# A change to a kernel

A Trainium2 kernel in raw Bass. Each change is traced through the code before it is run; then its result is given, and at the end why.

## The inputs

From the reference program:

~~~python
kernel_name = 'mk_adaln_ffn_d2_seqx_r8_c5d1bc'
~~~

The reference program's inputs, by name, type and shape:

~~~text
x: float32 [64, 32, 512]
cond_128: float32 [64, 128]
fside_S_0: float32 [32]
L0_cond_W0: float32 [128, 128]
L0_cond_b0: float32 [128]
L0_cond_W1: float32 [128, 128]
L0_cond_b1: float32 [128]
L0_cond_W2: float32 [128, 8]
L0_cond_b2: float32 [8]
L0_cond_weight: float32 [8, 32, 32, 1]
L0_cond_bias_k: float32 [8, 32]
L0_ffn_gate_w: float32 [8, 512]
L0_ffn_base_w: float32 [512, 512]
L0_ffn_base_b: float32 [512]
L0_ffn_lora_A: float32 [8, 16, 512]
L0_ffn_lora_B: float32 [8, 512, 16]
L1_cond_weight: float32 [32, 8, 9]
L1_cond_c_weight: float32 [32, 128]
L1_ffn_router_w: float32 [4, 512]
L1_ffn_A: float32 [4, 16, 512]
L1_ffn_B: float32 [4, 512, 16]
~~~

## The kernel

This version passes the check below. Parts that the changes do not touch are left out, as marked.

~~~python
from contextlib import ExitStack
import concourse.bass as bass
from concourse import mybir
F32 = mybir.dt.float32
F32R = mybir.dt.float32r
ALU = mybir.AluOpType
ACT = mybir.ActivationFunctionType
AX_X = mybir.AxisListType.X
def two_layer_mixer(nc: bass.Bass, x, cond, fside, W0, b0, W1, b1, W2, b2, mix_w, mix_b,
                    gate_w, base_w, base_b, lora_A, lora_B, conv_w, ctx_w, router_w, A1, B1, out):
    P = 128
    NB, C, D = x.shape
    TT = NB * C // P
    BT = P // C
    TG = 4
    G = TT // TG
    DC = D // P
    CD = cond.shape[1]
    K0 = W2.shape[1]
    E0, R, _ = lora_A.shape
    ER0 = E0 * R
    LG = ER0 + E0
    E1 = router_w.shape[0]
    ER1 = E1 * R
    PJ = ER1 + E1
    CI, TAPS = conv_w.shape[1:]
    PAD = TAPS // 2
    TA = 5
    TB = TAPS - TA
# ... lines 30 to 34 left out
    with ExitStack() as ctx:
        def sb(name, shape, dt=F32):
            return ctx.enter_context(nc.sbuf_tensor(name, shape, dt))
        def sem(name):
            return ctx.enter_context(nc.semaphore(name))
        ident = sb("ident", [P, P])
# ... lines 41 to 54 left out
        mixw_s = x1[0:K0, 0:C * C // D, :].rearrange("k t d -> k (t d)")
# ... lines 56 to 77 left out
        att3 = sb("att3", [NB, 3, 32])
        att3T = sb("att3T", [P, NB], F32R)
        attT = sb("attT", [K0, NB])
        mixT = sb("mixT", [P, TT, P])
# ... lines 82 to 86 left out
        pj_sum = sb("pj_sum", [P, PJ])
# ... lines 88 to 112 left out
        mixw3 = zh[:, :, :, :].rearrange("p t k e -> p (t k e)")[:, 0:C * C]
# ... lines 114 to 117 left out
        def gate_tiles(n, e):
            return dict(top=sb(f"top{n}", [P, TG]), above=sb(f"above{n}", [P, TG, e, 2, e]),
                        eq=sb(f"eq{n}", [P, TG, e, e]), rank=sb(f"rank{n}", [P, TG, e]),
                        dif=sb(f"dif{n}", [P, TG, e]), ex=sb(f"ex{n}", [P, TG, e]),
                        kept=sb(f"kept{n}", [P, TG, e]), tot=sb(f"tot{n}", [P, TG]),
                        inv=sb(f"inv{n}", [P, TG]), w=sb(f"w{n}", [P, TG, e]))
        gate0 = gate_tiles(0, E0)
        gate1 = gate_tiles(1, E1)
        ps = ctx.enter_context(nc.psum_tensor("ps", [P, 8, 512], F32))
        TP0, TP1, ZA, ZB, PR, Y = 0, 1, 2, 3, 4, 5
        MISC = 3
# ... lines 129 to 131 left out
        in_cond, in_w0, in_b0, in_w1, in_b1, in_w2, in_b2, in_mixw, in_mixb = (
            sem(f"in_{n}") for n in ("cond", "w0", "b0", "w1", "b1", "w2", "b2", "mixw", "mixb"))
# ... lines 134 to 139 left out
        att_max, att_exp, att_inv, att_ok, att3_zero, attT_mm, att3_hi, att3_ok, attT_ok = (
            sem(n) for n in ("att_max", "att_exp", "att_inv", "att_ok", "att3_zero", "attT_mm",
                             "att3_hi", "att3_ok", "attT_ok"))
        mixw3_zero, mixw3_hi, mixw3_ok, warm_ok, lgT_mm, lg_ok = (
            sem(n) for n in ("mixw3_zero", "mixw3_hi", "mixw3_ok", "warm_ok", "lgT_mm", "lg_ok"))
        mixb_mm, mixb_ok, ctx_mm, ctx_ok, mixw_mm, mixw_a, mixw_v = (
            sem(n) for n in ("mixb_mm", "mixb_ok", "ctx_mm", "ctx_ok", "mixw_mm", "mixw_a", "mixw_v"))
        sum_mm, sum_ok, mix_zero, tap_ok, pad_ok = (
            sem(n) for n in ("sum_mm", "sum_ok", "mix_zero", "tap_ok", "pad_ok"))
        inner_ok = sem("inner_ok")
        prep_mm, prep_hi, prep_ok = sem("prep_mm"), sem("prep_hi"), sem("prep_ok")
        c0_mm, c0_full, c0_hi, c0_lo, lg_mm, lg_out = (
            sem(n) for n in ("c0_mm", "c0_full", "c0_hi", "c0_lo", "lg_mm", "lg_out"))
# ... lines 153 to 162 left out
        def lg_unit(c0):
            moves = []
            for n, c in enumerate((c0, c0 + 1)):
                moves.append((n * LG, la_s[:, c * P:(c + 1) * P]))
                moves.append((n * LG + ER0, gw_s[:, c * P:(c + 1) * P]))
            return dict(need=[(in_lg, 32)], moves=moves, n=2 * LG,
                        full=lgT[:, c0:c0 + 2, :].rearrange("p c e -> p (c e)"))
        def base_unit(c):
            return dict(need=[(in_base, 16)], n=D, hi=base_h[:, c, :], lo=base_l[:, c, :],
                        moves=[(o * P, base_s[:, o, c * P:(c + 1) * P]) for o in range(DC)])
        def ctxw_unit():
            return dict(need=[(in_ctx, 16)], moves=[(0, ctxw_s[:, :])], full=ctxwT[:, :], n=P)
        def lb_unit():
            return dict(need=[(inner_ok, 1)], n=D, hi=lb_h[:, :], lo=lb_l[:, :], spread=DC,
                        moves=[(o * P, lb_s[:, o, :, :].rearrange("p e r -> p (e r)")) for o in range(DC)])
        def pj_unit(c, k0, k1):
            return dict(need=[(in_a1, 32), (pad_ok, 1)], n=(k1 - k0) * PJ,
                        hi=pj_h[:, c, k0:k1, :].rearrange("p k e -> p (k e)"),
                        lo=pj_l[:, c, k0:k1, :].rearrange("p k e -> p (k e)"),
                        moves=[((k - k0) * PJ, a1_s[:, c * P + 2 * PAD - k:c * P + 2 * PAD - k + P])
                               for k in range(k0, k1)])
        def tap_unit(k0, k1):
            return dict(need=[(tap_ok, TAPS)], n=(k1 - k0) * P,
                        hi=tap_h[:, k0:k1, :].rearrange("p k e -> p (k e)"),
                        lo=tap_l[:, k0:k1, :].rearrange("p k e -> p (k e)"),
                        moves=[((k - k0) * P, tapm[:, k, :]) for k in range(k0, k1)])
        def b1e_unit():
            return dict(need=[(inner_ok, 3)], n=D, hi=b1e_h[:, :], lo=b1e_l[:, :], spread=DC,
                        moves=[(o * P, b1e_s[:, o, :, :, :].rearrange("p a e r -> p (a e r)"))
                               for o in range(DC)])
        lg_units = [lg_unit(0), lg_unit(2)]
        for u, bank in zip(lg_units, (TP0, ZA)):
            u["bank"], u["src"] = bank, ps[:, bank, 0:u["n"]]
        units = [base_unit(c) for c in range(DC)] + [ctxw_unit(), lb_unit()]
        units += [pj_unit(c, *k) for c in range(DC) for k in ((0, TA), (TA, TAPS))]
        units += [tap_unit(k, k + 3) for k in range(0, TAPS, 3)] + [b1e_unit()]
        N1 = len(units)
        PREP_BANKS = (TP1, ZA, Y, Y + 1, Y + 2)
        for n, u in enumerate(units):
            u["bank"] = PREP_BANKS[n % len(PREP_BANKS)]
            before = [m for m in range(n) if units[m]["bank"] == u["bank"]]
            u["after"] = before[-1] + 1 if before else 0
            u["his"] = sum("hi" in v for v in units[:n + 1])
            u["src"] = ps[:, u["bank"], 0:u["n"]]
            if "spread" in u:
                u["src"] = u["src"].rearrange("p (o q) -> p q o", o=u["spread"])
                u["hi"], u["lo"] = (v.rearrange("p (q o) -> p q o", o=u["spread"]) for v in (u["hi"], u["lo"]))
        NBASE, NCTX, NPJ = DC, DC + 1, DC + 2 + 2 * DC
        late = list(range(N1))
        late.insert(late.index(NPJ) + 1, "pj_sum")
        late.insert(late.index(NCTX) + 2, "ctx")
        late.insert(late.index(NBASE) + 1, "base_sum")
        shares = [late[len(late) * t // TG:len(late) * (t + 1) // TG] for t in range(TG)]
        def copy_mix_blocks(copy, quads):
            for q in quads:
                for j in range(BT):
                    src = ps[q * C:(q + 1) * C, PR, :].rearrange("p (m n) -> p m n", n=NB)[:, :, j:NB:BT]
                    last = copy(mixT[j * C:(j + 1) * C, :, j * C + q:(j + 1) * C:BT], src.rearrange("p m n -> p n m"))
            return last
        def mw_half(where, half, a):
            rows = slice(half * ER1, (half + 1) * ER1)
            if where is ps:
                return ps[rows, TP1, 0:TG // 2 * P].rearrange("p (q n) -> p q n", n=P)
            return mwT[rows, :].rearrange("p (q a n) -> p q a n", a=2, n=P)[:, :, a, :]
        block = ctx.enter_context(nc.Block())
        @block.sync
        def _(sp):
            def load_x(g, t):
                sp.dma_start(xr[:, t, :], x_h[g, t]).then_inc(x_in[t], 16)
            def refill(g):
                for t in range(TG):
                    sp.wait_ge(c0_mm, TG * (g - 1) + t + 1)
                    sp.wait_ge(xb_ok, TG * (g - 1) + t + 1)
                    load_x(g, t)
            def store(g):
                for t in range(TG):
                    sp.wait_ge(out_ok, TG * (g + 1) + t + 1)
                    sp.dma_start(out_h[g, t], outb[:, t, :]).then_inc(out_done[t], 16)
            sp.dma_start(cond_s[:, :], cond).then_inc(in_cond, 16)
            sp.dma_start(w0_s[:, :], W0).then_inc(in_w0, 16)
            sp.dma_start(b0_s[:, :], b0.rearrange("(p a) -> p a", a=1)).then_inc(in_b0, 16)
            sp.dma_start(w1_s[:, :], W1).then_inc(in_w1, 16)
            sp.dma_start(mixw_s[:, :], mix_w.rearrange("k o i a -> k (o i a)")).then_inc(in_mixw, 16)
            sp.dma_start(b1_s[:, :], b1.rearrange("(p a) -> p a", a=1)).then_inc(in_b1, 16)
            sp.dma_start(w2_s[:, :], W2).then_inc(in_w2, 16)
            sp.dma_start(b2_s[:, :], b2.rearrange("(a k) -> a k", a=1)).then_inc(in_b2, 16)
            sp.dma_start(la_s[:, :], lora_A.rearrange("e r d -> (e r) d")).then_inc(in_lg, 16)
            sp.dma_start(gw_s[:, :], gate_w).then_inc(in_lg, 16)
            load_x(0, 0)
            sp.dma_start(mixb_s[:, :, :], mix_b.unsqueeze(1).to_broadcast([K0, BT, C])).then_inc(in_mixb, 16)
            sp.dma_start(base_s[:, :, :], base_w.rearrange("(o p) d -> p o d", p=P)).then_inc(in_base, 16)
            load_x(0, 1)
            sp.dma_start(ctxw_s[:, :], ctx_w.partition_broadcast(BT)).then_inc(in_ctx, 16)
            load_x(0, 2)
            sp.dma_start(lb_in, lora_B.rearrange("e (p o) r -> p e (o r)", p=P)).then_inc(in_lb, 16)
            load_x(0, 3)
            sp.dma_start(a1_s[0:ER1, PAD:PAD + D], A1.rearrange("e r d -> (e r) d")).then_inc(in_a1, 16)
            sp.dma_start(a1_s[ER1:PJ, PAD:PAD + D], router_w).then_inc(in_a1, 16)
            sp.dma_start(conv_s[:, :, :], conv_w.partition_broadcast(BT)).then_inc(in_conv, 16)
            sp.dma_start(fside_s[:, :], fside.rearrange("(p a) -> p a", a=1).partition_broadcast(BT)).then_inc(in_fside, 16)
            sp.dma_start(b1e_in, B1.rearrange("e (p o) r -> p e (o r)", p=P)).then_inc(in_b1e, 16)
            for t in range(TG):
                sp.sem_inc(out_done[t], 16)
            refill(1)
            with nc.sync.Fori(1, G - 1) as i:
                refill(i + 1)
                store(i - 1)
            store(G - 2)
            store(G - 1)
            for t in range(TG):
                sp.wait_ge(out_done[t], 16 * (G + 1))
        @block.gpsimd
        def _(pool):
            nc.gpsimd.memset(warm[:, :], 0.0).then_inc(warm_ok, 1)
            nc.gpsimd.memset(ident[:, :], 0.0).then_inc(const_step, 1)
            pool.wait_ge(const_step, 1)
            nc.gpsimd.affine_select(out=ident[:, :], in_=ident[:, :], compare_op=ALU.not_equal, fill=1.0,
                                    base=0, pattern=[[-1, P]], channel_multiplier=1).then_inc(consts, 1)
            nc.gpsimd.memset(ones[:, :], 1.0).then_inc(consts, 1)
            nc.gpsimd.memset(mixw3.bitcast(F32), 0.0).then_inc(mixw3_zero, 1)
            nc.gpsimd.memset(att3[:, :, :], 0.0).then_inc(att3_zero, 1)
            nc.gpsimd.memset(mixT[:, :, :], 0.0).then_inc(mix_zero, 1)
            nc.gpsimd.memset(ones_r[:, :].bitcast(F32), 1.0).then_inc(consts, 1)
            nc.gpsimd.memset(lower[:, :, :], 1.0).then_inc(const_step, 1)
# ... lines 287 to 309 left out
            for n in range(2):
                nc.gpsimd.tensor_copy(b1e_s[:, :, n, :, :],
                                      b1e_in.rearrange("p e (o r) -> p o e r", r=R)).then_inc(inner_ok, 1)
            def bias_x(i, t, l1):
                pool.wait_ge(x_in[t], 16 * (i + 1))
                if l1:
                    pool.wait_ge(x1_ok, TG * (i - 1) + t + 1)
                nc.gpsimd.tensor_tensor(xb[:, t, :], xr[:, t, :], baseb_s[:, :], ALU.add).then_inc(xb_step, 1)
                pool.wait_ge(bias_ok, TG * i + t + 1)
                pool.wait_ge(xb_step, TG * i + t + 1)
                nc.gpsimd.tensor_tensor(xb[:, t, :], xb[:, t, :], xb_b[:, :], ALU.add).then_inc(xb_ok, 1)
            def context(p, after):
                if after:
                    pool.wait_ge(pj_ok, p)
                nc.gpsimd.tensor_tensor(pj_ctx[:, :, :], pj_sum[:, :].unsqueeze(1).to_broadcast([P, TG, PJ]),
                                        ctxbias[:, bass.ds(TG * p, TG)].unsqueeze(2).to_broadcast([P, TG, PJ]),
                                        ALU.mult).then_inc(pj_ctx_ok, 1)
            pool.wait_ge(in_baseb, 16)
            for t in range(TG):
                bias_x(0, t, False)
            pool.wait_ge(sum_ok, 3)
            pool.wait_ge(ctx_ok, 1)
            context(0, False)
            with nc.gpsimd.Fori(1, G) as i:
                for t in range(TG):
# ... lines 335 to 337 left out
        def _(act):
            def prep(n):
                u = units[n]
                if "hi" in u:
                    act.wait_ge(prep_mm, n + 1)
                    nc.scalar.activation(u["hi"], u["src"], ACT.Copy).then_inc(prep_hi, 1)
            act.wait_ge(warm_ok, 1)
            nc.scalar.activation(warm[:, :], warm[:, :], ACT.Gelu)
            act.wait_ge(in_b0, 16)
            act.wait_ge(h1_mm, 1)
            nc.scalar.activation(h1T[:, :], ps[:, MISC, 0:NB], ACT.Gelu, bias=b0_s[:, :]).then_inc(h1_ok, 1)
            act.wait_ge(in_b1, 16)
            act.wait_ge(h2_mm, 1)
            nc.scalar.activation(h2T[:, :], ps[:, MISC, 0:NB], ACT.Gelu, bias=b1_s[:, :]).then_inc(h2_ok, 1)
            act.wait_ge(att_max, 1)
            nc.scalar.activation(att_e[:, :], ps[0:NB, Y, 0:K0], ACT.Exp, bias=att_m[:, :],
                                 accum_out=att_s[:, :]).then_inc(att_exp, 1)
            for n, u in enumerate(lg_units):
                act.wait_ge(lgT_mm, n + 1)
                nc.scalar.activation(u["full"], u["src"], ACT.Copy).then_inc(lg_ok, 1)
            act.wait_ge(mixw_mm, 1)
            act.wait_ge(mix_zero, 1)
            copy_mix_blocks(nc.scalar.copy, (0, 1)).then_inc(mixw_a, 1)
            act.wait_ge(sum_mm, 1)
            nc.scalar.activation(lg_sum[:, :], ps[:, MISC, 0:LG], ACT.Copy).then_inc(sum_ok, 1)
            def late_step(n):
                if n == "base_sum":
                    act.wait_ge(sum_mm, 2)
                    nc.scalar.activation(base_sum[:, :], ps[:, MISC, 0:D], ACT.Copy).then_inc(sum_ok, 1)
                elif n == "pj_sum":
                    act.wait_ge(sum_mm, 3)
                    nc.scalar.activation(pj_sum[:, :], ps[:, MISC, 0:PJ], ACT.Copy).then_inc(sum_ok, 1)
                elif n != "ctx":
                    prep(n)
            def bias_term(i, t, first):
                if not first:
                    act.wait_ge(xb_ok, TG * i + t)
                nc.scalar.activation(xb_b[:, :], base_sum[:, :], ACT.Copy,
                                     scale=mixbias[:, bass.ds(TG * i + t, 1)]).then_inc(bias_ok, 1)
            def keep_x1(i, t):
                act.wait_ge(out_ok, TG * (i - 1) + t + 1)
                act.wait_ge(x1_ok, TG * (i - 1) + t + 1)
                nc.scalar.activation(x1p[:, t, :], x1[:, t, :], ACT.Copy).then_inc(x1p_ok, 1)
            def phase1(i, l0, l1, shares=None):
                p = i - 1
                for t in range(TG):
                    if l0:
                        act.wait_ge(c0_mm, TG * i + t + 1)
                        nc.scalar.activation(c0f[:, t, :], ps[:, TP0, :], ACT.Copy).then_inc(c0_full, 1)
                    for n in (shares[t] if shares else ()):
                        late_step(n)
                    if l1:
                        if t + 1 < TG:
                            act.wait_ge(x1T_mm, TG * p + t + 2)
                            nc.scalar.activation(x1Th[:, (t + 1) % 2, :], ps[:, TP1, :], ACT.Copy).then_inc(x1T_hi, 1)
                        act.wait_ge(za_mm, TG * p + t + 1)
                        nc.scalar.activation(zh[:, t, 0:TA, :].rearrange("p k e -> p (k e)"),
                                             ps[:, ZA, 0:TA * PJ], ACT.Copy).then_inc(za_hi, 1)
                        act.wait_ge(zb_mm, TG * p + t + 1)
                        nc.scalar.activation(zh[:, t, TA:TAPS, :].rearrange("p k e -> p (k e)"),
                                             ps[:, ZB, 0:TB * PJ], ACT.Copy).then_inc(zb_hi, 1)
                        keep_x1(i, t)
                        if l0:
                            bias_term(i, t, False)
                if shares:
                    act.wait_ge(mixb_ok, 1)
                    for t in range(TG):
                        bias_term(0, t, t == 0)
            def phase2(i, l0, l1):
                if l0:
                    act.wait_ge(dif0_ok, i + 1)
                    nc.scalar.activation(gate0["ex"][:, :, :], gate0["dif"][:, :, :], ACT.Exp).then_inc(ex0_ok, 1)
                if l1:
                    act.wait_ge(dif1_ok, i)
                    nc.scalar.activation(gate1["ex"][:, :, :], gate1["dif"][:, :, :], ACT.Exp).then_inc(ex1_ok, 1)
                if l0:
                    act.wait_ge(lwT_mm, i + 1)
                    nc.scalar.activation(lwTh[:, :], ps[:, TP0, :], ACT.Copy).then_inc(lwT_hi, 1)
                if l1:
                    act.wait_ge(mwT_mm, i)
                    for a in range(2):
                        nc.scalar.activation(mw_half(mwT, 0, a), mw_half(ps, a, a), ACT.Copy).then_inc(mwT_hi, 1)
                if l0:
                    act.wait_ge(x1T_mm, TG * i + 1)
                    nc.scalar.activation(x1Th[:, 0, :], ps[:, TP1, :], ACT.Copy).then_inc(x1T_hi, 1)
            phase1(0, True, False, shares)
            phase2(0, True, False)
            with nc.scalar.Fori(1, G) as i:
                phase1(i, True, True)
                phase2(i, True, True)
            phase1(G, False, True)
            phase2(G, False, True)
        @block.vector
        def _(dve):
            def prep(n):
                u = units[n]
                if "hi" in u:
                    dve.wait_ge(prep_hi, u["his"])
                    nc.vector.tensor_tensor(u["lo"], u["src"], u["hi"].bitcast(F32), ALU.subtract).then_inc(prep_ok, 1)
                else:
                    dve.wait_ge(prep_mm, n + 1)
                    nc.vector.tensor_copy(u["full"], u["src"]).then_inc(prep_ok, 1)
            dve.wait_ge(condT_mm, 1)
            nc.vector.tensor_copy(condT[:, :], ps[:, MISC, 0:NB]).then_inc(condT_ok, 1)
            dve.wait_ge(in_mixw, 16)
            dve.wait_ge(mixw3_zero, 1)
            for n in range(2):
                nc.vector.tensor_copy(mixw3[32 * n:32 * n + K0, :], mixw_s).then_inc(mixw3_hi, 1)
            dve.wait_ge(att_mm, 1)
            nc.vector.reduce_max(att_m[:, :], ps[0:NB, Y, 0:K0], AX_X, negate=True).then_inc(att_max, 1)
            dve.wait_ge(att_exp, 1)
            nc.vector.reciprocal(att_r[:, :], att_s[:, :]).then_inc(att_inv, 1)
            dve.wait_ge(att_inv, 1)
            dve.wait_ge(att3_zero, 1)
            nc.vector.tensor_scalar(att3[:, :, 0:K0], att_e[:, :].unsqueeze(1).to_broadcast([NB, 3, K0]),
                                    att_r[:, 0:1], None, ALU.mult).then_inc(att_ok, 1)
            dve.wait_ge(mixw3_hi, 1)
            nc.vector.tensor_tensor(mixw3[64:64 + K0, :], mixw_s, mixw3[0:K0, :].bitcast(F32),
                                    ALU.subtract).then_inc(mixw3_ok, 1)
            dve.wait_ge(attT_mm, 1)
            nc.vector.tensor_copy(att3T[0:64 + K0, :], ps[0:64 + K0, MISC, 0:NB]).then_inc(att3_hi, 1)
            dve.wait_ge(att3_hi, 1)
            nc.vector.tensor_tensor(att3T[32:32 + K0, :], ps[32:32 + K0, MISC, 0:NB],
                                    att3T[32:32 + K0, :].bitcast(F32), ALU.subtract).then_inc(att3_ok, 1)
            nc.vector.tensor_copy(attT[:, :], ps[0:K0, MISC, 0:NB]).then_inc(attT_ok, 1)
            dve.wait_ge(mixw_mm, 1)
            dve.wait_ge(mix_zero, 1)
            copy_mix_blocks(nc.vector.tensor_copy, (2, 3)).then_inc(mixw_v, 1)
            dve.wait_ge(mixb_mm, 1)
            for j in range(BT):
                last = nc.vector.tensor_copy(mixbias[j * C:(j + 1) * C, :], ps[j * C:(j + 1) * C, Y + 1, j:NB:BT])
            last.then_inc(mixb_ok, 1)
            dve.wait_ge(consts, 4)
            dve.wait_ge(mixb_ok, 1)
            dve.wait_ge(sum_ok, 1)
            def gates(i, g, logits, e, scale, step_sem, dif_ok, ex_ok, n0, out_w):
                count = [0]
                def step(ins):
                    count[0] += 1
                    ins.then_inc(step_sem, 1)
                    dve.wait_ge(step_sem, n0 + count[0])
# ... lines 479 to 484 left out
                nc.vector.tensor_tensor(g["dif"][:, :, :], logits,
                                        g["top"][:, :].unsqueeze(2).to_broadcast([P, TG, e]),
                                        ALU.subtract).then_inc(dif_ok, 1)
                low = lower[:, 0:e, 0:e].unsqueeze(1).to_broadcast([P, TG, e, e])
                step(nc.vector.tensor_tensor(above[:, :, :, 1, :], g["eq"][:, :, :, :], low, ALU.mult))
# ... lines 490 to 499 left out
            GATE_STEPS = 7
            def minus_hi(lo, bank, hi):
                return nc.vector.tensor_tensor(lo, bank, hi.bitcast(F32), ALU.subtract)
            def late_step(n):
                if n == "ctx":
                    dve.wait_ge(ctx_mm, 1)
                    dve.wait_ge(in_fside, 16)
                    for j in range(BT):
                        rows = slice(j * C, (j + 1) * C)
                        last = nc.vector.tensor_scalar(ctxbias[rows, :], ps[rows, MISC, j:NB:BT],
                                                       fside_s[rows, 0:1], None, ALU.add)
                    last.then_inc(ctx_ok, 1)
                elif n not in ("base_sum", "pj_sum"):
                    prep(n)
            def phase1(i, l0, l1, shares=None):
                p = i - 1
                for t in range(TG):
                    if l0:
                        dve.wait_ge(c0_full, TG * i + t + 1)
                        nc.vector.tensor_copy(c0h[:, t, :], c0f[:, t, :]).then_inc(c0_hi, 1)
                        dve.wait_ge(c0_hi, TG * i + t + 1)
                        minus_hi(c0l[:, t, :], c0f[:, t, :], c0h[:, t, :]).then_inc(c0_lo, 1)
                    for n in (shares[t] if shares else ()):
                        late_step(n)
                    if l1:
                        if t + 1 < TG:
                            dve.wait_ge(x1T_hi, TG * p + t + 2)
                            minus_hi(x1Tl[:, (t + 1) % 2, :], ps[:, TP1, :], x1Th[:, (t + 1) % 2, :]).then_inc(x1T_lo, 1)
                        dve.wait_ge(za_hi, TG * p + t + 1)
                        minus_hi(zl[:, t, 0:TA, :].rearrange("p k e -> p (k e)"), ps[:, ZA, 0:TA * PJ],
                                 zh[:, t, 0:TA, :].rearrange("p k e -> p (k e)")).then_inc(za_lo, 1)
                        dve.wait_ge(zb_hi, TG * p + t + 1)
                        minus_hi(zl[:, t, TA:TAPS, :].rearrange("p k e -> p (k e)"), ps[:, ZB, 0:TB * PJ],
                                 zh[:, t, TA:TAPS, :].rearrange("p k e -> p (k e)")).then_inc(zb_lo, 1)
                    if l0:
                        dve.wait_ge(lg_mm, TG * i + t + 1)
                        nc.vector.scalar_tensor_tensor(out=lgs[:, t, :], in0=lg_sum[:, :],
                                                       scalar=mixbias[:, bass.ds(TG * i + t, 1)],
                                                       in1=ps[:, PR, 0:LG], op0=ALU.mult, op1=ALU.add).then_inc(lg_out, 1)
            def phase2(i, l0, l1):
                p = i - 1
                if l0:
                    dve.wait_ge(lg_out, TG * (i + 1))
                    gates(i + 1, gate0, lgs[:, :, ER0:LG], E0, SCALE0, gate0_step, dif0_ok, ex0_ok,
                          GATE_STEPS * i, None)
                    nc.vector.tensor_tensor(lw[:, :, :].rearrange("p t (e r) -> p t e r", r=R),
                                            lgs[:, :, 0:ER0].rearrange("p t (e r) -> p t e r", r=R),
                                            gate0["w"][:, :, :].unsqueeze(3).to_broadcast([P, TG, E0, R]),
                                            ALU.mult).then_inc(lw_ok, 1)
                if l1:
                    dve.wait_ge(pj_mm, i)
                    dve.wait_ge(pj_ctx_ok, i)
                    nc.vector.tensor_tensor(pj[:, :, :], ps[:, PR, 0:TG * PJ].rearrange("p (t e) -> p t e", e=PJ),
                                            pj_ctx[:, :, :], ALU.add).then_inc(pj_ok, 1)
                    dve.wait_ge(pj_ok, i)
                    gates(i, gate1, pj[:, :, ER1:PJ], E1, SCALE1, gate1_step, dif1_ok, ex1_ok,
                          GATE_STEPS * p, None)
                    nc.vector.tensor_tensor(mw[:, :, :].rearrange("p t (e r) -> p t e r", r=R),
                                            pj[:, :, 0:ER1].rearrange("p t (e r) -> p t e r", r=R),
                                            gate1["w"][:, :, :].unsqueeze(3).to_broadcast([P, TG, E1, R]),
                                            ALU.mult).then_inc(mw_ok, 1)
                if l0:
                    dve.wait_ge(lwT_hi, i + 1)
                    minus_hi(lwTl[:, :], ps[:, TP0, :], lwTh[:, :]).then_inc(lwT_lo, 1)
                def make_x1(t):
                    dve.wait_ge(y_mm, TG * i + t + 1)
                    dve.wait_ge(xb_ok, TG * i + t + 1)
                    if l1:
                        dve.wait_ge(x1p_ok, TG * p + t + 1)
                    nc.vector.tensor_tensor(x1[:, t, :], ps[:, y_bank[t], :], xb[:, t, :], ALU.add).then_inc(x1_ok, 1)
                def make_out(t):
                    dve.wait_ge(d_mm, TG * p + t + 1)
                    dve.wait_ge(x1p_ok, TG * p + t + 1)
                    dve.wait_ge(out_done[t], 16 * i)
                    nc.vector.tensor_tensor(outb[:, t, :], ps[:, ZA + t % 2, :], x1p[:, t, :], ALU.add).then_inc(out_ok, 1)
                if l0:
                    for t in range(TG - 1):
                        make_x1(t)
                if l1:
                    for a in range(2):
                        dve.wait_ge(mwT_hi, 2 * p + a + 1)
                        minus_hi(mw_half(mwT, 1, a), mw_half(ps, a, a), mw_half(mwT, 0, a)).then_inc(mwT_lo, 1)
                    make_out(0)
                    make_out(1)
                if l0:
                    dve.wait_ge(x1T_hi, TG * i + 1)
                    minus_hi(x1Tl[:, 0, :], ps[:, TP1, :], x1Th[:, 0, :]).then_inc(x1T_lo, 1)
                if l0:
                    make_x1(TG - 1)
                if l1:
                    make_out(2)
                    make_out(3)
            dve.sem_inc(out_ok, TG)
            phase1(0, True, False, shares)
            phase2(0, True, False)
            with nc.vector.Fori(1, G) as i:
                phase1(i, True, True)
                phase2(i, True, True)
            phase1(G, False, True)
            phase2(G, False, True)
        @block.tensor
        def _(pe):
            def prep(n):
                u = units[n]
                for s, v in u["need"]:
                    pe.wait_ge(s, v)
                if u["after"]:
                    pe.wait_ge(prep_ok, u["after"])
                elif u["bank"] == Y + 1:
                    pe.wait_ge(mixb_ok, 1)
                transposes(u).then_inc(prep_mm, 1)
            def transposes(u):
                for col, src in u["moves"]:
                    rows, cols = src.shape
                    last = nc.tensor.transpose(ps[0:cols, u["bank"], col:col + rows], src, ident[0:rows, 0:rows])
                return last
            pe.wait_ge(consts, 1)
            pe.wait_ge(in_cond, 16)
            nc.tensor.transpose(ps[:, MISC, 0:NB], cond_s[:, :], ident[0:NB, 0:NB]).then_inc(condT_mm, 1)
            pe.wait_ge(in_w0, 16)
            pe.wait_ge(condT_ok, 1)
            nc.tensor.matmul(ps[:, MISC, 0:NB], w0_s[:, :], condT[:, :], start=True, stop=True).then_inc(h1_mm, 1)
            pe.wait_ge(in_w1, 16)
            pe.wait_ge(h1_ok, 1)
            nc.tensor.matmul(ps[:, MISC, 0:NB], w1_s[:, :], h1T[:, :], start=True, stop=True).then_inc(h2_mm, 1)
            pe.wait_ge(consts, 2)
            pe.wait_ge(in_b2, 16)
            nc.tensor.matmul(ps[0:NB, Y, 0:K0], ones[0:1, 0:NB], b2_s[:, :], start=True, stop=False)
            pe.wait_ge(in_w2, 16)
            pe.wait_ge(h2_ok, 1)
            nc.tensor.matmul(ps[0:NB, Y, 0:K0], h2T[:, :], w2_s[:, :], start=False, stop=True).then_inc(att_mm, 1)
            pe.wait_ge(in_lg, 32)
            for u in lg_units:
                transposes(u).then_inc(lgT_mm, 1)
            pe.wait_ge(att_ok, 1)
            nc.tensor.transpose(ps[0:96, MISC, 0:NB], att3[:, :, :].rearrange("b n k -> b (n k)"),
                                ident[0:NB, 0:NB]).then_inc(attT_mm, 1)
            pe.wait_ge(mixw3_ok, 1)
            pe.wait_ge(mixw3_hi, 2)
            pe.wait_ge(att3_ok, 1)
            for m in range(C * C // P):
                last = nc.tensor.matmul(ps[:, PR, m * NB:(m + 1) * NB], mixw3[0:64 + K0, m * P:(m + 1) * P],
                                        att3T[0:64 + K0, :], start=True, stop=True)
            last.then_inc(mixw_mm, 1)
            pe.wait_ge(in_mixb, 16)
            pe.wait_ge(attT_ok, 1)
            nc.tensor.matmul(ps[:, Y + 1, 0:NB], mixb_s[:, :, :].rearrange("k j o -> k (j o)"), attT[:, :],
                             start=True, stop=True).then_inc(mixb_mm, 1)
            pe.wait_ge(lg_ok, 2)
            for c in range(DC):
                last = nc.tensor.matmul(ps[:, MISC, 0:LG], ones[:, :], lgT[:, c, :], start=c == 0, stop=c == DC - 1)
            last.then_inc(sum_mm, 1)
            pe.wait_ge(mixw_a, 1)
            pe.wait_ge(mixw_v, 1)
            def hi_lo(dst, stationary, moving, start=True, stop=True):
                n = len(stationary)
                for c in range(n):
                    (sh, sl), (mh, ml) = stationary[c], moving[c]
                    nc.tensor.matmul(dst, sh, mh, start=start and c == 0, stop=False)
                    end = stop and c == n - 1
                    last = nc.tensor.matmul(dst, sh, ml, start=False, stop=end and sl is None)
                    if sl is not None:
                        last = nc.tensor.matmul(dst, sl, mh, start=False, stop=end)
                return last
            def transpose_x1(t):
                for c in range(DC):
                    last = nc.tensor.transpose(ps[:, TP1, c * P:(c + 1) * P], x1[:, t, c * P:(c + 1) * P], ident[:, :])
                last.then_inc(x1T_mm, 1)
            def project_x1(t, bank, k0, k1):
                s = t % 2
                cols = [slice(c * P, (c + 1) * P) for c in range(DC)]
                return hi_lo(ps[:, bank, 0:(k1 - k0) * PJ],
                             [(x1Th[:, s, c], x1Tl[:, s, c]) for c in cols],
                             [(pj_h[:, c, k0:k1, :].rearrange("p k e -> p (k e)"),
                               pj_l[:, c, k0:k1, :].rearrange("p k e -> p (k e)")) for c in range(DC)])
            def base(t):
                cols = [slice(c * P, (c + 1) * P) for c in range(DC)]
                hi_lo(ps[:, y_bank[t], :], [(c0h[:, t, c], c0l[:, t, c]) for c in cols],
                      [(base_h[:, c, :], base_l[:, c, :]) for c in range(DC)], stop=False)
            def experts0(t):
                cols = slice(t * P, (t + 1) * P)
                hi_lo(ps[:, y_bank[t], :], [(lwTh[:, cols], lwTl[:, cols])], [(lb_h[:, :], lb_l[:, :])],
                      start=False).then_inc(y_mm, 1)
            def experts1(t):
                cols = slice(t * P, (t + 1) * P)
                nc.tensor.matmul(ps[:, ZA + t % 2, :], mwT[:, cols], b1e_h[:, :], start=True, stop=False)
                nc.tensor.matmul(ps[:, ZA + t % 2, :], mwT[:, cols], b1e_l[:, :], start=False,
                                 stop=True).then_inc(d_mm, 1)
            def late_step(n):
                if n == "base_sum":
                    pe.wait_ge(consts, 3)
                    pe.wait_ge(prep_ok, NBASE)
                    pe.wait_ge(sum_ok, 1)
                    hi_lo(ps[:, MISC, 0:D], [(ones_r[:, :], None)] * DC,
                          [(base_h[:, c, :], base_l[:, c, :]) for c in range(DC)]).then_inc(sum_mm, 1)
                elif n == "ctx":
                    pe.wait_ge(prep_ok, NCTX)
                    pe.wait_ge(sum_ok, 2)
                    nc.tensor.matmul(ps[:, MISC, 0:NB], ctxwT[:, :], condT[:, :], start=True, stop=True).then_inc(ctx_mm, 1)
                elif n == "pj_sum":
                    pe.wait_ge(prep_ok, NPJ)
                    pe.wait_ge(ctx_ok, 1)
                    hi_lo(ps[:, MISC, 0:PJ], [(ones_r[:, :], None)] * DC,
                          [(pj_h[:, c, PAD, :], pj_l[:, c, PAD, :]) for c in range(DC)]).then_inc(sum_mm, 1)
                else:
                    prep(n)
            def phase1(i, l0, l1, shares=None):
                p = i - 1
                for t in range(TG):
                    if l0:
                        pe.wait_ge(x_in[t], 16 * (i + 1))
                        if t:
                            pe.wait_ge(c0_full, TG * i + t)
                        for c in range(DC):
                            last = nc.tensor.matmul(ps[:, TP0, c * P:(c + 1) * P], xr[:, t, c * P:(c + 1) * P],
                                                    mixT[:, bass.ds(TG * i + t, 1), :].rearrange("p a o -> p (a o)"),
                                                    start=True, stop=True)
                        last.then_inc(c0_mm, 1)
                    for n in (shares[t] if shares else ()):
                        late_step(n)
                    if l1:
                        pe.wait_ge(x1T_lo, TG * p + t + 1)
                        if t + 1 < TG:
                            transpose_x1(t + 1)
                        if t:
                            pe.wait_ge(za_lo, TG * p + t)
                        else:
                            pe.wait_ge(out_ok, TG * p + 3)
                        project_x1(t, ZA, 0, TA).then_inc(za_mm, 1)
                        if t:
                            pe.wait_ge(zb_lo, TG * p + t)
                        else:
                            pe.wait_ge(out_ok, TG * p + 4)
                        project_x1(t, ZB, TA, TAPS).then_inc(zb_mm, 1)
                    if l0:
                        pe.wait_ge(c0_full, TG * i + t + 1)
                        if t:
                            pe.wait_ge(lg_out, TG * i + t)
                        for c in range(DC):
                            last = nc.tensor.matmul(ps[:, PR, 0:LG], c0f[:, t, c * P:(c + 1) * P], lgT[:, c, :],
                                                    start=c == 0, stop=c == DC - 1)
                        last.then_inc(lg_mm, 1)
                if shares:
                    pe.wait_ge(prep_ok, N1)
            def phase2(i, l0, l1):
                p = i - 1
                if l0:
                    pe.wait_ge(c0_lo, TG * i + 1)
                    base(0)
                if l1:
                    pe.wait_ge(zb_lo, TG * i)
                    if l0:
                        pe.wait_ge(lg_out, TG * (i + 1))
                    hi_lo(ps[:, PR, 0:TG * PJ], [(tap_h[:, k, :], tap_l[:, k, :]) for k in range(TAPS)],
                          [(zh[:, :, k, :], zl[:, :, k, :]) for k in range(TAPS)]).then_inc(pj_mm, 1)
                if l0:
                    pe.wait_ge(c0_lo, TG * i + 2)
                    base(1)
                    pe.wait_ge(lw_ok, i + 1)
                    for t in range(TG):
                        last = nc.tensor.transpose(ps[:, TP0, t * P:(t + 1) * P], lw[:, t, :], ident[:, :])
                    last.then_inc(lwT_mm, 1)
                    pe.wait_ge(c0_lo, TG * i + 3)
                    base(2)
                    pe.wait_ge(lwT_lo, i + 1)
                    for t in range(TG - 1):
                        experts0(t)
                if l1:
                    pe.wait_ge(mw_ok, i)
                    for q in range(TG // 2):
                        last = nc.tensor.transpose(ps[:, TP1, q * P:(q + 1) * P],
                                                   mw[:, 2 * q:2 * q + 2, :].rearrange("p a e -> p (a e)"), ident[:, :])
                    last.then_inc(mwT_mm, 1)
                if l0:
                    pe.wait_ge(c0_lo, TG * i + 4)
                    pe.wait_ge(x1_ok, TG * i + 1)
                    base(3)
                if l1:
                    for t in range(2):
                        pe.wait_ge(mwT_lo, 2 * p + t + 1)
                        experts1(t)
                if l0:
                    transpose_x1(0)
                    experts0(3)
                if l1:
                    for t in (2, 3):
                        pe.wait_ge(out_ok, TG * i + t - 1)
                        experts1(t)
            phase1(0, True, False, shares)
            phase2(0, True, False)
            with nc.tensor.Fori(1, G) as i:
                phase1(i, True, True)
                phase2(i, True, True)
            phase1(G, False, True)
            phase2(G, False, True)
_INS = ["x", "cond_128", "fside_S_0", "L0_cond_W0", "L0_cond_b0", "L0_cond_W1", "L0_cond_b1", "L0_cond_W2",
        "L0_cond_b2", "L0_cond_weight", "L0_cond_bias_k", "L0_ffn_gate_w", "L0_ffn_base_w", "L0_ffn_base_b",
        "L0_ffn_lora_A", "L0_ffn_lora_B", "L1_cond_weight", "L1_cond_c_weight", "L1_ffn_router_w",
        "L1_ffn_A", "L1_ffn_B"]
_OUTS = [((64, 32, 512), "float32")]
def kernel(**inputs):
    import numpy as _np
    import concourse.bacc as _bacc
    from concourse import mybir as _mybir
    from concourse.bass_utils import run_bass_kernel_spmd as _run
    nc = _bacc.Bacc("TRN2", target_bir_lowering=False, num_devices=1)
    arrays, args = {}, []
    for name in _INS:
        a = _np.ascontiguousarray(inputs[name])
        arrays[f"in_{name}_dram"] = a
        args.append(nc.dram_tensor(f"in_{name}_dram", a.shape, _mybir.dt.from_np(a.dtype), kind="ExternalInput").ap())
    for i, (shape, dtype) in enumerate(_OUTS):
        dt = _mybir.dt.from_np(_np.dtype(dtype))
        args.append(nc.dram_tensor(f"out_{i}_dram", shape, dt, kind="ExternalOutput").ap())
# ... lines 814 to 817 left out
~~~

## The check

Each version is built for the chip and then run in the instruction-level simulator with its race detector on. The run must end, and the outputs must be finite and agree with the reference within bounds. A version can fail by a data race, a semaphore race, a deadlock, NaN or inf, wrong values, a read of memory that it has not written, or a refusal by the build. The simulator fills memory that was never written with NaN and refuses most reads of bytes that still belong to an earlier tile.

## Change 1, to the kernel above

~~~diff
--- before.py
+++ after.py
@@ -199,7 +199,7 @@
         N1 = len(units)
         PREP_BANKS = (TP1, ZA, Y, Y + 1, Y + 2)
         for n, u in enumerate(units):
-            u["bank"] = PREP_BANKS[n % len(PREP_BANKS)]
+            u["bank"] = PREP_BANKS[(n - N1 + 2) % len(PREP_BANKS)]
             before = [m for m in range(n) if units[m]["bank"] == u["bank"]]
             u["after"] = before[-1] + 1 if before else 0
             u["his"] = sum("hi" in v for v in units[:n + 1])
@@ -209,15 +209,15 @@
                 u["hi"], u["lo"] = (v.rearrange("p (q o) -> p q o", o=u["spread"]) for v in (u["hi"], u["lo"]))
         NBASE, NCTX, NPJ = DC, DC + 1, DC + 2 + 2 * DC
         late = list(range(N1))
-        late.insert(late.index(NPJ) + 1, "pj_sum")
+        late.append("pj_sum")
         late.insert(late.index(NCTX) + 2, "ctx")
         late.insert(late.index(NBASE) + 1, "base_sum")
         shares = [late[len(late) * t // TG:len(late) * (t + 1) // TG] for t in range(TG)]
-        def copy_mix_blocks(copy, quads):
+        def copy_mix_blocks(copy, quads, tiles):
             for q in quads:
                 for j in range(BT):
-                    src = ps[q * C:(q + 1) * C, PR, :].rearrange("p (m n) -> p m n", n=NB)[:, :, j:NB:BT]
-                    last = copy(mixT[j * C:(j + 1) * C, :, j * C + q:(j + 1) * C:BT], src.rearrange("p m n -> p n m"))
+                    src = ps[q * C:(q + 1) * C, PR, :].rearrange("p (m n) -> p m n", n=NB)[:, :, j:NB:BT][:, :, tiles]
+                    last = copy(mixT[j * C:(j + 1) * C, tiles, j * C + q:(j + 1) * C:BT], src.rearrange("p m n -> p n m"))
             return last
         def mw_half(where, half, a):
             rows = slice(half * ER1, (half + 1) * ER1)
@@ -241,8 +241,8 @@
             sp.dma_start(cond_s[:, :], cond).then_inc(in_cond, 16)
             sp.dma_start(w0_s[:, :], W0).then_inc(in_w0, 16)
             sp.dma_start(b0_s[:, :], b0.rearrange("(p a) -> p a", a=1)).then_inc(in_b0, 16)
+            sp.dma_start(mixw_s[:, :], mix_w.rearrange("k o i a -> k (o i a)")).then_inc(in_mixw, 16)
             sp.dma_start(w1_s[:, :], W1).then_inc(in_w1, 16)
-            sp.dma_start(mixw_s[:, :], mix_w.rearrange("k o i a -> k (o i a)")).then_inc(in_mixw, 16)
             sp.dma_start(b1_s[:, :], b1.rearrange("(p a) -> p a", a=1)).then_inc(in_b1, 16)
             sp.dma_start(w2_s[:, :], W2).then_inc(in_w2, 16)
             sp.dma_start(b2_s[:, :], b2.rearrange("(a k) -> a k", a=1)).then_inc(in_b2, 16)
@@ -357,7 +357,8 @@
                 nc.scalar.activation(u["full"], u["src"], ACT.Copy).then_inc(lg_ok, 1)
             act.wait_ge(mixw_mm, 1)
             act.wait_ge(mix_zero, 1)
-            copy_mix_blocks(nc.scalar.copy, (0, 1)).then_inc(mixw_a, 1)
+            for tiles in (slice(0, TG), slice(TG, TT)):
+                copy_mix_blocks(nc.scalar.copy, (0, 1), tiles).then_inc(mixw_a, 1)
             act.wait_ge(sum_mm, 1)
             nc.scalar.activation(lg_sum[:, :], ps[:, MISC, 0:LG], ACT.Copy).then_inc(sum_ok, 1)
             def late_step(n):
@@ -399,14 +400,15 @@
                         keep_x1(i, t)
                         if l0:
                             bias_term(i, t, False)
-                if shares:
-                    act.wait_ge(mixb_ok, 1)
-                    for t in range(TG):
-                        bias_term(0, t, t == 0)
+                    if shares and t:
+                        act.wait_ge(mixb_ok, 1)
+                        bias_term(0, t - 1, t == 1)
             def phase2(i, l0, l1):
                 if l0:
                     act.wait_ge(dif0_ok, i + 1)
                     nc.scalar.activation(gate0["ex"][:, :, :], gate0["dif"][:, :, :], ACT.Exp).then_inc(ex0_ok, 1)
+                if not l1:
+                    bias_term(0, TG - 1, False)
                 if l1:
                     act.wait_ge(dif1_ok, i)
                     nc.scalar.activation(gate1["ex"][:, :, :], gate1["dif"][:, :, :], ACT.Exp).then_inc(ex1_ok, 1)
@@ -443,6 +445,9 @@
             dve.wait_ge(mixw3_zero, 1)
             for n in range(2):
                 nc.vector.tensor_copy(mixw3[32 * n:32 * n + K0, :], mixw_s).then_inc(mixw3_hi, 1)
+            dve.wait_ge(mixw3_hi, 1)
+            nc.vector.tensor_tensor(mixw3[64:64 + K0, :], mixw_s, mixw3[0:K0, :].bitcast(F32),
+                                    ALU.subtract).then_inc(mixw3_ok, 1)
             dve.wait_ge(att_mm, 1)
             nc.vector.reduce_max(att_m[:, :], ps[0:NB, Y, 0:K0], AX_X, negate=True).then_inc(att_max, 1)
             dve.wait_ge(att_exp, 1)
@@ -451,9 +456,6 @@
             dve.wait_ge(att3_zero, 1)
             nc.vector.tensor_scalar(att3[:, :, 0:K0], att_e[:, :].unsqueeze(1).to_broadcast([NB, 3, K0]),
                                     att_r[:, 0:1], None, ALU.mult).then_inc(att_ok, 1)
-            dve.wait_ge(mixw3_hi, 1)
-            nc.vector.tensor_tensor(mixw3[64:64 + K0, :], mixw_s, mixw3[0:K0, :].bitcast(F32),
-                                    ALU.subtract).then_inc(mixw3_ok, 1)
             dve.wait_ge(attT_mm, 1)
             nc.vector.tensor_copy(att3T[0:64 + K0, :], ps[0:64 + K0, MISC, 0:NB]).then_inc(att3_hi, 1)
             dve.wait_ge(att3_hi, 1)
@@ -462,7 +464,8 @@
             nc.vector.tensor_copy(attT[:, :], ps[0:K0, MISC, 0:NB]).then_inc(attT_ok, 1)
             dve.wait_ge(mixw_mm, 1)
             dve.wait_ge(mix_zero, 1)
-            copy_mix_blocks(nc.vector.tensor_copy, (2, 3)).then_inc(mixw_v, 1)
+            for tiles in (slice(0, TG), slice(TG, TT)):
+                copy_mix_blocks(nc.vector.tensor_copy, (2, 3), tiles).then_inc(mixw_v, 1)
             dve.wait_ge(mixb_mm, 1)
             for j in range(BT):
                 last = nc.vector.tensor_copy(mixbias[j * C:(j + 1) * C, :], ps[j * C:(j + 1) * C, Y + 1, j:NB:BT])
@@ -599,6 +602,7 @@
             phase2(G, False, True)
         @block.tensor
         def _(pe):
+            KB = (4, 1, 2, 2, 3)
             def prep(n):
                 u = units[n]
                 for s, v in u["need"]:
@@ -613,27 +617,35 @@
                     rows, cols = src.shape
                     last = nc.tensor.transpose(ps[0:cols, u["bank"], col:col + rows], src, ident[0:rows, 0:rows])
                 return last
+            def keep_busy(n):
+                for _ in range(n):
+                    nc.tensor.matmul(ps[:, Y + 2, 0:P], ident[:, :], ident[:, :], start=True, stop=True)
             pe.wait_ge(consts, 1)
+            keep_busy(KB[0])
             pe.wait_ge(in_cond, 16)
             nc.tensor.transpose(ps[:, MISC, 0:NB], cond_s[:, :], ident[0:NB, 0:NB]).then_inc(condT_mm, 1)
+            keep_busy(KB[1])
             pe.wait_ge(in_w0, 16)
             pe.wait_ge(condT_ok, 1)
             nc.tensor.matmul(ps[:, MISC, 0:NB], w0_s[:, :], condT[:, :], start=True, stop=True).then_inc(h1_mm, 1)
+            keep_busy(KB[2])
             pe.wait_ge(in_w1, 16)
             pe.wait_ge(h1_ok, 1)
             nc.tensor.matmul(ps[:, MISC, 0:NB], w1_s[:, :], h1T[:, :], start=True, stop=True).then_inc(h2_mm, 1)
+            keep_busy(KB[3])
             pe.wait_ge(consts, 2)
             pe.wait_ge(in_b2, 16)
             nc.tensor.matmul(ps[0:NB, Y, 0:K0], ones[0:1, 0:NB], b2_s[:, :], start=True, stop=False)
             pe.wait_ge(in_w2, 16)
             pe.wait_ge(h2_ok, 1)
             nc.tensor.matmul(ps[0:NB, Y, 0:K0], h2T[:, :], w2_s[:, :], start=False, stop=True).then_inc(att_mm, 1)
+            keep_busy(KB[4])
+            pe.wait_ge(att_ok, 1)
+            nc.tensor.transpose(ps[0:96, MISC, 0:NB], att3[:, :, :].rearrange("b n k -> b (n k)"),
+                                ident[0:NB, 0:NB]).then_inc(attT_mm, 1)
             pe.wait_ge(in_lg, 32)
             for u in lg_units:
                 transposes(u).then_inc(lgT_mm, 1)
-            pe.wait_ge(att_ok, 1)
-            nc.tensor.transpose(ps[0:96, MISC, 0:NB], att3[:, :, :].rearrange("b n k -> b (n k)"),
-                                ident[0:NB, 0:NB]).then_inc(attT_mm, 1)
             pe.wait_ge(mixw3_ok, 1)
             pe.wait_ge(mixw3_hi, 2)
             pe.wait_ge(att3_ok, 1)
@@ -735,12 +747,13 @@
                         pe.wait_ge(c0_full, TG * i + t + 1)
                         if t:
                             pe.wait_ge(lg_out, TG * i + t)
+                        elif shares:
+                            pe.wait_ge(mixw_a, 2)
+                            pe.wait_ge(mixw_v, 2)
                         for c in range(DC):
                             last = nc.tensor.matmul(ps[:, PR, 0:LG], c0f[:, t, c * P:(c + 1) * P], lgT[:, c, :],
                                                     start=c == 0, stop=c == DC - 1)
                         last.then_inc(lg_mm, 1)
-                if shares:
-                    pe.wait_ge(prep_ok, N1)
             def phase2(i, l0, l1):
                 p = i - 1
                 if l0:
@@ -786,7 +799,9 @@
                         pe.wait_ge(out_ok, TG * i + t - 1)
                         experts1(t)
             phase1(0, True, False, shares)
+            pe.wait_ge(prep_ok, N1 - 2)
             phase2(0, True, False)
+            pe.wait_ge(prep_ok, N1)
             with nc.tensor.Fori(1, G) as i:
                 phase1(i, True, True)
                 phase2(i, True, True)
~~~

### Trace

1. The hunks in order.
- Prep banks: the index becomes `(n - N1 + 2) % 5`. This touches `u["bank"]` and `u["after"]`.
- `"pj_sum"` moves to the end of `late`, and the shares change.
- `copy_mix_blocks` takes `tiles`. This touches PR, `mixT`, `mixw_a` and `mixw_v`.
- SP: the `mixw_s` load goes ahead of W1.
- ACT: two copy rounds. `bias_term(0, ...)` is spread over t=1..3 and phase2(0). This touches `xb_b`, `base_sum`, `mixbias` and `bias_ok`.
- DVE: the `mixw3` low part moves before the `att_mm` wait, and there are two copy rounds.
- PE: `keep_busy` writes bank Y+2, and `attT` is transposed before `lg_units`. PE waits for `mixw_a`/`mixw_v` 2 before the first PR logits. `prep_ok N1` is split into N1-2 before phase2(0) and N1 after it.

2. Sizes. NB=64, C=32, D=512 give TT=16, BT=4, G=4, DC=4. `tap_unit(k, k + 3)` stays inside TAPS only for a multiple of 3, so 9 is taken. Units 0-3 are base, 4 ctxw, 5 lb, 6-13 pj, 14-16 tap and 17 b1e, so N1=18. NBASE=4, NCTX=5, NPJ=14.

3. New banks, (n-16)%5: unit 0 Y+2, 1 TP1, 2 ZA, 3 Y, 4 Y+1, 5 Y+2, ..., 13 Y, 14 Y+1, 15 Y+2, 16 TP1, 17 ZA. Who last read each bank before its first use?
- Y+2: only `keep_busy` wrote it, and that is PE itself.
- ZA: `lg_units[1]`, covered by `pe.wait_ge(lg_ok, 2)`.
- Y: the softmax reads by DVE and ACT, covered by `att_ok`.
- Y+1: unit 4 has `after` 0, so it takes `elif u["bank"] == Y + 1: pe.wait_ge(mixb_ok, 1)`.
- TP1 is unused so far.

Later units use `after`, e.g. unit 5 waits for `prep_ok` 1 and unit 17 for 13. Each count includes the DVE read, which, for a unit with `hi`, itself follows ACT's `prep_hi`.

4. Late list: 0,1,2,3,4,base_sum,5,6,ctx,7,...,17,pj_sum, 21 entries. The shares are [0-4], [base_sum,5,6,ctx,7], [8-12] and [13-17,pj_sum]. On PE, base_sum needs `prep_ok` 4 and `sum_ok` 1, ctx needs `prep_ok` 5 and `sum_ok` 2, and pj_sum needs `prep_ok` 14 and `ctx_ok`. All of these come from entries earlier in the list, and the three engines walk the same list, so there is no cycle.

5. Does pj_sum in MISC (3, also ZB) collide with the first ZB projection in phase1(1), now that it is later? ACT reads MISC in share 3. ACT's `x1T_hi` in phase2(0) comes after it in the strict FIFO, DVE waits for `x1T_hi` before `x1T_lo`, and PE waits for `x1T_lo` 1 before `project_x1`. That closes it.

6. `mixT` split. `tiles` is 0:4, then 4:16. The source slice is [32, 8, 16] cut to 4 or 12, and the destination's last dim j*32+q : (j+1)*32 : 4 has 8 elements. The shapes match, in SBUF written by ACT/DVE from fp32 PSUM. PE starts phase1(0) after `mixw_a` 1 and `mixw_v` 1. The first t=0 matmul reads `mixT` tile 0, and tiles 4-15 being written are disjoint. Tile 1 onwards is read after the wait for 2.

7. PR still being read when PE writes it? The first PE write is the logits at t=0, behind `pe.wait_ge(mixw_a, 2)` and `mixw_v` 2. ACT handles quadrants 0,1 and DVE 2,3, so the two do not share a bank × quadrant. ACT increments `mixw_a` twice before it reaches `c0_full`, and neither round depends on later PE work. No deadlock.

8. ACT bias terms. bias_term(0,0) runs at t=1, after share 1. Is `base_sum`, written by ACT in that same share, complete by then? A same-engine read-after-write is not safe from FIFO order alone. In between, ACT's prep(7) waits for `prep_mm` 8. PE issues unit 7 after ctx, and ctx waits for `sum_ok` 2, which is the increment of the `base_sum` write. So the data has landed. `mixbias` is covered by `mixb_ok`.

9. `xb_b` reuse. bias_term(0,1) waits for `xb_ok` 1, (0,2) for 2, and (0,3), in phase2(0), for 3. `if not l1` holds only for i=0, since phase2(G) has l1 true. In the loop, (1,0) waits for `xb_ok` 4. Pool waits for `bias_ok` t+1. The counts are 4 from four calls, as before.

10. Could ACT blocking at t=2 on `xb_ok` 1 hang? Pool must finish its preamble, `in_baseb`, `x_in[0]` and `bias_ok` 1. The printed part of the preamble does not depend on ACT past t=1. Lines 287-309 are left out, as are the tensor aliases in 56-77, so a Pool wait there or an alias of `xb` tiles 1-3 cannot be checked. At phase2(0), `ex0_ok` is issued before bias_term(0,3), so DVE's gates do not wait on it. Pool then reaches `sum_ok` 3, already given.

11. Phase2(0) after `prep_ok` 16. base(0..2) write Y banks (`y_bank` is left out, and base(3) waits for `x1_ok`, which fits reuse of the first bank). Units 13, 14, 15 held Y, Y+1, Y+2, and `prep_ok` 16 covers them. TP0 is not a prep bank.

TP1: unit 16 needs `prep_ok` 17, while `transpose_x1(0)` writes TP1. What orders it? `pe.wait_ge(x1_ok, 1)` before base(3). make_x1(0) sits on DVE after prep(16) and prep(17) in a strict FIFO, and prep(16) itself followed ACT's read. So both reads have ended. ZA with unit 17 is untouched in phase2(0). The `prep_ok` N1 wait precedes the loop and its first ZA write, and covers `tap_h` and `b1e_h` too, first read in phase2(1).

12. DVE move. `mixw3[64:64+K0]` needs `mixw3_zero`, waited above, and `mixw3_hi` 1, i.e. rows 0:K0. `mixw_s` lives in `x1`, first overwritten by make_x1, later on DVE. PE keeps `mixw3_ok` 1 and `mixw3_hi` 2.

13. PE attT move. MISC was last read by ACT for h2, and `h2_ok` is waited. `att_ok` needs `att_exp`, which ACT issues before its `lgT_mm` wait, so the new order makes no cycle. The later MISC sum stands behind `attT_ok`, DVE's last read of it.

14. `keep_busy`. `ident` is fp32 SBUF, ready at `consts` 1. The output is 128 columns of fp32, one bank, start and stop both true, never read. None falls between the two matmuls of the open group in Y. Unit 0 later overwrites Y+2, and matmuls complete in program order. The operands are legal.

15. Weighing. No printed access is left unordered and no count is off. The riskiest new access is `transpose_x1(0)` into TP1 while only `prep_ok` 16 has been waited for. It is closed by `pe.wait_ge(x1_ok, TG * i + 1)` together with DVE order. The remaining doubt is in the unseen aliases and Pool lines. The forecast is a pass.

Verdict before the run: it passes the check (chance of passing: 85 in 100).

### Result

The version passed the check.

## Why change 1 passed

A near version failed with a data race:

~~~text
PsumBankConflict: PSUM bank conflict (core 0): PE WRITE(ps) and the earlier DVE READ(ps) both use PSUM bank 5, partitions 0-31, and nothing orders them: the earlier instruction is DVE instruction #63 and engine PE is only synchronized with DVE instructions through #59.
Prior Instruction I-668 : DVE TensorTensor wait:S[prep_hi]>=17 out=[dt.float32r@b1e_l_set:[[512, 128], [1, 512]]] in=[dt.float32@ps_set+2560:[[4096, 128], [1, 128], [128, 4]], dt.float32@b1e_h_set:[[512, 128], [1, 512]]] op=AluOpType.subtract  update:S[prep_ok]++1
[cut]
~~~

From that version to this one:

~~~diff
--- before.py
+++ after.py
@@ -200,5 +200,5 @@
         PREP_BANKS = (TP1, ZA, Y, Y + 1, Y + 2)
         for n, u in enumerate(units):
-            u["bank"] = PREP_BANKS[n % len(PREP_BANKS)]
+            u["bank"] = PREP_BANKS[(n - N1 + 2) % len(PREP_BANKS)]
             before = [m for m in range(n) if units[m]["bank"] == u["bank"]]
             u["after"] = before[-1] + 1 if before else 0
@@ -208,5 +208,5 @@
                 u["src"] = u["src"].rearrange("p (o q) -> p q o", o=u["spread"])
                 u["hi"], u["lo"] = (v.rearrange("p (q o) -> p q o", o=u["spread"]) for v in (u["hi"], u["lo"]))
-        NBASE, NCTX, NLB, NPJ = DC, DC + 1, DC + 2, DC + 2 + 2 * DC
+        NBASE, NCTX, NPJ = DC, DC + 1, DC + 2 + 2 * DC
         late = list(range(N1))
         late.append("pj_sum")
@@ -800,5 +800,5 @@
                         experts1(t)
             phase1(0, True, False, shares)
-            pe.wait_ge(prep_ok, NLB)
+            pe.wait_ge(prep_ok, N1 - 2)
             phase2(0, True, False)
             pe.wait_ge(prep_ok, N1)
~~~

The easiest place to break is the first `base(0)` in `phase2(0)`. It writes a Y bank just after the prep units used those banks, and the old wait for all of `N1` is gone from before it. With `N1` = 18 and the new index, units 13, 14 and 15 sit in `Y`, `Y + 1` and `Y + 2`. `pe.wait_ge(prep_ok, N1 - 2)` waits for 16, so DVE has read all three. Units 16 and 17 sit in `TP1` and `ZA`. The first `transpose_x1(0)` into `TP1` follows `pe.wait_ge(x1_ok, TG * i + 1)`, and DVE reaches that increment only after both prep reads. `ZA` is first written after `prep_ok` `N1`.

The near version kept `n % len(PREP_BANKS)`, which puts unit 17 (`b1e`) in index 2, bank 5 (`Y`), and waited only for `NLB` = 6. The message shows that read: `b1e_l_set`, `prep_hi` 17, `ps_set+2560` = 5 × 512. PE was synchronised through DVE #59, which by count is unit 13, the `prep_ok` 14 that `pj_sum` waits for; the read is #63. The PE write is cut off; likely it is the first `base(0)`. The rule, from the message and the PSUM page: two engines on one bank and quadrant must be ordered. The passing kernel before the change had `pe.wait_ge(prep_ok, N1)` there.

On a chip. No chip run of this version is shown, and a pass in the simulator leaves that open.

The trace in hindsight. The forecast was right. Step 11 decided it: it placed units 13 to 15 in the Y banks under `prep_ok` 16 and closed `TP1` by `x1_ok` and DVE order. Step 3 supplied the bank numbers, and they recount. One sentence of step 4 is false: `sum_ok` 1 does not come from an entry of the list but from ACT's `lg_sum` copy ahead of `phase1`. That makes no cycle, since the copy precedes the list, so its conclusion stands. Step 2 inferred TAPS = 9 and so `N1` = 18; the message's `prep_hi` 17 agrees, being 18 units less the one without `hi`. Step 10 left open the Pool lines and aliases, and step 11 guessed at `y_bank`, all left out; the pass shows no fault the checker sees there.

To carry over. When a full wait before a phase is lowered or moved, list which bank each still-unwaited unit occupies and match it against the banks that phase writes. The bank rotation and the wait count must be checked together, since here neither alone would keep the Y banks safe.
